# A change to a kernel

A Trainium2 kernel in raw Bass. Each change is traced through the code before it is run; then its result is given, and at the end why.

## The inputs

From the reference program:

~~~python
kernel_name = 'mk_dlrm_tower_d1_rec_r8_1a7abc'
~~~

The reference program's inputs, by name, type and shape:

~~~text
dense_ctx: float32 [512, 16]
ids: int32 [512, 39]
tbl_0: float32 [12500, 16]
tbl_1: float32 [12500, 16]
tbl_2: float32 [1250, 16]
tbl_3: float32 [1250, 16]
tbl_4: float32 [1000, 16]
tbl_5: float32 [1000, 16]
tbl_6: float32 [1250, 16]
tbl_7: float32 [125000, 16]
tbl_8: float32 [12500, 16]
tbl_9: float32 [1250, 16]
tbl_10: float32 [1250, 16]
tbl_11: float32 [1000, 16]
tbl_12: float32 [1250, 16]
tbl_13: float32 [1250, 16]
tbl_14: float32 [125000, 16]
tbl_15: float32 [1000, 16]
tbl_16: float32 [12500, 16]
tbl_17: float32 [1250, 16]
tbl_18: float32 [1250, 16]
tbl_19: float32 [125000, 16]
tbl_20: float32 [125000, 16]
tbl_21: float32 [1250, 16]
tbl_22: float32 [12500, 16]
tbl_23: float32 [12500, 16]
tbl_24: float32 [125000, 16]
tbl_25: float32 [12500, 16]
tbl_26: float32 [12500, 16]
tbl_27: float32 [12500, 16]
tbl_28: float32 [1250, 16]
tbl_29: float32 [125000, 16]
tbl_30: float32 [12500, 16]
tbl_31: float32 [125000, 16]
tbl_32: float32 [1000, 16]
tbl_33: float32 [1000, 16]
tbl_34: float32 [125000, 16]
tbl_35: float32 [1250, 16]
tbl_36: float32 [125000, 16]
tbl_37: float32 [125000, 16]
tbl_38: float32 [12500, 16]
W_top1: float32 [400, 512]
b_top1: float32 [512]
W_top2: float32 [512, 256]
b_top2: float32 [256]
W_top3: float32 [256, 1]
L0_rec_W0: float32 [128, 1521]
L0_rec_b0: float32 [128]
L0_rec_W1: float32 [128, 4992]
L0_rec_b1: float32 [128]
L0_rec_W2: float32 [128, 4992]
L0_rec_b2: float32 [128]
~~~

## The kernel

This version passes the check below.

~~~python
from contextlib import ExitStack
import numpy as np
import concourse.bass as bass
from concourse import mybir
F32 = mybir.dt.float32
F32R = mybir.dt.float32r
I32 = mybir.dt.int32
U32 = mybir.dt.uint32
ALU = mybir.AluOpType
ACT = mybir.ActivationFunctionType
AX = mybir.AxisListType
P = 128
B, F, D, H = 512, 39, 16, 128
FI, FO = 4, -(-F // 4)
FP = FI * FO
F1 = F + 1
CB = P // FI
COLS = CB * D
CHUNKS = B // CB
GB = P // D
GROUPS = CB // GB
R0 = F + 1
K0 = 3 * R0
T0 = (F // 2 + 1 + 2) // 3
COPIES = -(-(2 * R0 + F + 3 * T0) // F)
HID1, HID2, DENSE = 512, 256, 16
XT = 4
W1_PARTS = 3
C_FI, C_B, C_MASK = 0, FI, FI + CB
C_ID = C_MASK + GB
C_ALL = C_ID + P
JB = 4
OWNERS = "ADADAADADA"
BLOCKS = len(OWNERS)
HALF = BLOCKS // 2
NA, ND = OWNERS.count("A"), OWNERS.count("D")
NA0, ND0 = OWNERS[:HALF].count("A"), OWNERS[:HALF].count("D")
YA, YD = 4, 2
assert NA * GROUPS % YA == 0 and ND * GROUPS % YD == 0 and JB * BLOCKS >= F > JB * (BLOCKS - 1)
CHAINS = 2
STEPS = JB * ND
S_HALF = JB * NA0
S_CHAIN = F - STEPS
S_SUM = S_CHAIN + CHAINS
SLOTS = S_SUM + 1
L0_TILES, L0_PRODS = 4, 2
L0_AFTER = ((0, 3), (0, 8), (1, 3), (1, 8), (2, 3), (2, 8), (3, 1))
L0_AFTER_0 = ((1, 3), (1, 6), (1, 9), (2, 2), (2, 5), (2, 8), (3, 1))
LAY_AFTER, X0T_AFTER, G_AFTER = (0, 1), (1, 1), 6
DIAG_AFTER = {0: 0, 2: 1, 4: 2, 6: 3}
def lay_group(prev):
    return 0 if prev else 1
def fields_of(q):
    return range(JB * q, min(JB * q + JB, F))
def slot_of(q):
    return JB * OWNERS[:q].count("A")
def uses_before(i, ring, x):
    if i >= ring:
        return T0 * x + i - ring + 1
    return 0 if isinstance(x, int) and x == 0 else T0 * (x - 1) + range(i, T0, ring)[-1] + 1
def wait_done(engine, semaphore, count):
    if not (isinstance(count, int) and count <= 0):
        engine.wait_ge(semaphore, count)
def build(nc, a):
    ctx = ExitStack()
    with ctx:
        def sb(name, shape, dt=F32):
            return ctx.enter_context(nc.sbuf_tensor(name, shape, dt))
        def ps(name, shape=(P, 512), dt=F32):
            return ctx.enter_context(nc.psum_tensor(name, list(shape), dt))
        def sem(name):
            return ctx.enter_context(nc.semaphore(name))
        const = sb("const", [P, C_ALL])
        rows = sb("rows", [P, CHUNKS, FO], I32)
        first_row = sb("first_row", [P, FO], I32)
        emb = sb("emb", [P, 2, FO * D])
        wide = sb("wide", [P, D, FP])
        x0 = sb("x0", [FP, COLS])
        x0t = sb("x0t", [P, XT, GROUPS * F1])
        w0 = sb("w0", [K0, T0, H])
        w1h = sb("w1h", [P, F * H], F32R)
        w1l = sb("w1l", [P, F * H], F32R)
        w2 = sb("w2", [P, F, H])
        x0a = sb("x0a", [K0, COLS])
        tiles = sb("tiles", [K0, L0_TILES, COLS])
        prod0 = sb("prod0", [K0, L0_PRODS, COLS])
        x1 = sb("x1", [P, COLS])
        x1h = sb("x1h", [P, COLS], F32R)
        x1l = sb("x1l", [P, COLS], F32R)
        prods = sb("prods", [P, H, SLOTS])
        b1 = sb("b1", [P, H])
        chain = sb("chain", [P, CHAINS, H])
        x2t = sb("x2t", [P, GROUPS, H])
        diag = sb("diag", [P, 2, GB, F1])
        gram = sb("gram", [P, F1, B])
        z = sb("z", [P, 2, B])
        wt3 = sb("wt3", [P, HID2 // P])
        bias = sb("bias", [P, 2])
        bias2d = sb("bias2d", [P, 1])
        bt1 = sb("bt1", [P, HID1 // P])
        bt2 = sb("bt2", [P, HID2 // P])
        y = sb("y", [1, B])
        w0ab = gram[0:K0, 0:4, :].rearrange("p j b -> p (j b)")[:, 0:2 * T0 * H].rearrange("p (i n) -> p i n", i=2)
        after = prods[:, :, :].rearrange("p h s -> p (h s)")
        assert SLOTS * H >= 2 * HID1 + HID1 // P * HID2
        wt1 = after[:, 0:2 * HID1].rearrange("p (i n) -> p i n", i=2)
        wt2 = after[:, 2 * HID1:2 * HID1 + HID1 // P * HID2].rearrange("p (i n) -> p i n", i=HID1 // P)
        wt1_0, wt1d, dense = x1[:, :], x0a[0:DENSE, :], tiles[0:DENSE, 0, :]
        h1, h2 = gram[:, 0:4, :], gram[:, 4:6, :]
        scratch = nc.dram_tensor("x0_rows", (CHUNKS, COPIES * F, COLS), F32, kind="Internal").ap()
        acc0, misc = ps("acc0"), ps("misc")
        ya = [ps(f"ya{i}") for i in range(YA)]
        yd = [ps(f"yd{i}") for i in range(YD)]
        ids_in, const_in, w0_in, w1_in, w2_in = (sem(n) for n in ("ids_in", "const_in", "w0_in", "w1_in", "w2_in"))
        bias_in, mlp0_in, mlp_in, out_done = sem("bias_in"), sem("mlp0_in"), sem("mlp_in"), sem("out_done")
        gathered = [sem(f"gathered{i}") for i in range(2)]
        tile_in = [sem(f"tile_in{i}") for i in range(L0_TILES)]
        bias2d_ready = sem("bias2d_ready")
        w0_ready = sem("w0_ready")
        w1h_ready, w1_split = sem("w1h_ready"), sem("w1_split")
        rows_ready = sem("rows_ready")
        ones_ready = sem("ones_ready")
        wide_ready = sem("wide_ready")
        lay_done, x0_ready = sem("lay_done"), sem("x0_ready")
        scratch_in = sem("scratch_in")
        x0a_in = sem("x0a_in")
        prod0_ready, l0_done = sem("prod0_ready"), sem("l0_done")
        x1_ready = sem("x1_ready")
        x1h_front, x1h_back = sem("x1h_front"), sem("x1h_back")
        x1_front, x1_back = sem("x1_front"), sem("x1_back")
        z_sums = sem("z_sums")
        ya_ready, yd_ready = sem("ya_ready"), sem("yd_ready")
        ya_used, yd_used = sem("ya_used"), sem("yd_used")
        sums_done = sem("sums_done")
        x0t_done, x0t_ready = sem("x0t_done"), sem("x0t_ready")
        diag_ready = sem("diag_ready")
        g_done, g_ready = sem("g_done"), sem("g_ready")
        tail_mm, tail_act = sem("tail_mm"), sem("tail_act")
        FRONT, BACK = slice(0, (GROUPS - 1) * P), slice((GROUPS - 1) * P, COLS)
        def chunk_rows(c):
            return scratch[bass.ds(c, 1), :, :].rearrange("c r n -> (c r) n")
        def turned(c):
            return x0t[:, bass.ds(c & (XT - 1), 1), :].rearrange("p c n -> p (c n)")
        def w1_part(i):
            return slice(i * F // W1_PARTS * H, (i + 1) * F // W1_PARTS * H)
        def multiply0(engine, x, i):
            if i == 0:
                engine.wait_ge(x0a_in, 3 * 16 * (x + 1))
            slot = i % L0_TILES
            engine.wait_ge(tile_in[slot], 16 * (x * len(range(slot, T0, L0_TILES)) + i // L0_TILES + 1))
            wait_done(engine, l0_done, uses_before(i, L0_PRODS, x))
            engine.tensor_tensor(prod0[:, i % L0_PRODS, :], tiles[:, slot, :], x0a[:, :],
                                 ALU.mult).then_inc(prod0_ready, 1)
        hid, hid2 = (acc0, ya[0], ya[1], ya[2]), (yd[1], ya[3])
        block = ctx.enter_context(nc.Block())
        @block.sync
        def _(sp):
            def load_layer0(x):
                ready, free = 16 * (x + 1), T0 * x
                if not isinstance(x, int):
                    free = sp.to_reg(free)
                sp.wait_ge(scratch_in, ready)
                wait_done(sp, prod0_ready, free)
                for u in range(3):
                    sp.dma_start(x0a[u * R0:(u + 1) * R0, :], chunk_rows(x)[0:R0, :]).then_inc(x0a_in, 16)
                for i in range(T0):
                    wait_done(sp, prod0_ready, uses_before(i, L0_TILES, x))
                    sp.dma_start(tiles[:, i % L0_TILES, :],
                                 chunk_rows(x)[3 * i:3 * i + K0, :]).then_inc(tile_in[i % L0_TILES], 16)
            sp.dma_start(rows[:, :, :], a["ids"]).then_inc(ids_in, 16)
            sp.dma_start(first_row[:, :], a["first_row"]).then_inc(ids_in, 16)
            sp.dma_start(const[:, :], a["const"]).then_inc(const_in, 16)
            sp.dma_start(w0ab, a["w0ab"]).then_inc(w0_in, 16)
            for i, name in enumerate(("b0", "b2")):
                sp.dma_start(bias[:, i:i + 1], a[name].rearrange("(p o) -> p o", o=1)).then_inc(bias_in, 16)
            sp.dma_start(b1[:, :], a["b1"].rearrange("(o h) -> o h", o=1).to_broadcast([P, H])
                         ).then_inc(bias_in, 16)
            sp.dma_start(w2[:, :, :], a["w1"]).then_inc(w1_in, 16)
            load_layer0(0)
            load_layer0(1)
            sp.wait_ge(w1_split, W1_PARTS)
            sp.dma_start(w2[:, :, :], a["w2"]).then_inc(w2_in, 16)
            with sp.Fori(2, CHUNKS) as x:
                load_layer0(x)
            sp.dma_start(wt3[:, :], a["w_top3"]).then_inc(mlp_in, 16)
            sp.dma_start(bt1[:, :], a["b_top1"]).then_inc(mlp_in, 16)
            sp.dma_start(bt2[:, :], a["b_top2"]).then_inc(mlp_in, 16)
            sp.wait_ge(prod0_ready, T0 * CHUNKS)
            sp.dma_start(wt1d, a["W_top1"][3 * H:, :]).then_inc(mlp0_in, 16)
            sp.dma_start(dense, a["dense_t"]).then_inc(mlp0_in, 16)
            sp.wait_ge(x1_back, CHUNKS)
            sp.wait_ge(z_sums, CHUNKS)
            sp.dma_start(wt1_0, a["W_top1"][0:H, :]).then_inc(mlp0_in, 16)
            sp.wait_ge(sums_done, 2 * GROUPS * CHUNKS)
            sp.dma_start(wt1, a["W_top1"][H:3 * H, :].rearrange("(i p) n -> p i n", p=P)).then_inc(mlp_in, 16)
            sp.dma_start(wt2, a["W_top2"].rearrange("(i p) n -> p i n", p=P)).then_inc(mlp_in, 16)
            sp.wait_ge(tail_act, 8)
            sp.dma_start(a["out"].rearrange("b o -> o b"), y[:, :]).then_inc(out_done, 16)
            sp.wait_ge(out_done, 16)
        @block.gpsimd
        def _(pool):
            def gather(c, fo_range):
                wait_done(pool, wide_ready, c - 1)
                for fo in fo_range:
                    pool.indirect_dma_start(
                        emb[:, c % 2, fo * D:(fo + 1) * D], None, a["tables"],
                        bass.IndirectOffsetOnAxis(ap=rows[:, c, fo:fo + 1].bitcast(U32), axis=0),
                    ).then_inc(gathered[c % 2], 16)
            def widen(c):
                pool.wait_ge(gathered[c % 2], 16 * FO * (c // 2 + 1))
                if c:
                    pool.wait_ge(lay_done, c)
                e = emb[:, c % 2, :].rearrange("p (f d o) -> p d f o", d=D, o=1).to_broadcast([P, D, FO, FI])
                mask = const[:, C_FI:C_FI + FI].rearrange("p (d f o) -> p d f o", d=1, f=1)
                pool.tensor_tensor(wide[:, :, :].rearrange("p d (f o) -> p d f o", o=FI), e,
                                   mask.to_broadcast([P, D, FO, FI]), ALU.mult).then_inc(wide_ready, 1)
            def block_diagonal(c, g):
                n = GROUPS * c + g
                pool.wait_ge(x0t_ready, c + 1)
                wait_done(pool, g_done, n - 1)
                row = x0t[:, c % XT, g * F1:(g + 1) * F1].rearrange("p (o j) -> p o j", o=1)
                mask = const[:, C_MASK:C_MASK + GB].rearrange("p (b o) -> p b o", o=1)
                pool.tensor_tensor(diag[:, n % 2, :, :], row.to_broadcast([P, GB, F1]),
                                   mask.to_broadcast([P, GB, F1]), ALU.mult).then_inc(diag_ready, 1)
            pool.wait_ge(ids_in, 2 * 16)
            base = first_row[:, :].rearrange("p (o f) -> p o f", o=1).to_broadcast([P, CHUNKS, FO])
            pool.tensor_tensor(rows[:, :, :], rows[:, :, :], base, ALU.add).then_inc(rows_ready, 1)
            pool.wait_ge(rows_ready, 1)
            gather(0, range(FO))
            gather(1, range(1))
            pool.memset(x0t[:, :, :].rearrange("p c (g j) -> p (c g) j", j=F1)[:, :, F:F1], 1.0).then_inc(ones_ready, 1)
            pool.wait_ge(const_in, 16)
            pool.wait_ge(ones_ready, 1)
            widen(0)
            gather(1, range(1, FO))
            gather(2, range(2))
            widen(1)
            gather(2, range(2, FO))
            for c in range(CHUNKS):
                if c + 2 < CHUNKS:
                    widen(c + 2)
                for i in range(T0):
                    if c + 1 < CHUNKS:
                        multiply0(pool, c + 1, i)
                    if i in DIAG_AFTER:
                        block_diagonal(c, DIAG_AFTER[i])
                    if c + 3 < CHUNKS and 2 * i < FO:
                        gather(c + 3, range(2 * i, 2 * i + 2))
        @block.tensor
        def _(pe):
            def lay_out(c):
                pe.wait_ge(wide_ready, c + 1)
                for d in range(D):
                    mm = pe.matmul(misc[0:FP, d * CB:(d + 1) * CB], wide[:, d, :], const[:, C_B:C_B + CB],
                                   start=True, stop=True)
                mm.then_inc(lay_done, 1)
            def turn_x0(c):
                for g in range(GROUPS):
                    mm = pe.transpose(misc[:, g * F:(g + 1) * F], x0[0:F, g * P:(g + 1) * P],
                                      const[0:F, C_ID:C_ID + F])
                mm.then_inc(x0t_done, 1)
            def layer0(x, i):
                pe.wait_ge(prod0_ready, T0 * x + i + 1)
                if i == 0:
                    wait_done(pe, x1_ready, x)
                pe.matmul(acc0[:, :], w0[:, i, :], prod0[:, i % L0_PRODS, :],
                          start=(i == 0), stop=(i == T0 - 1)).then_inc(l0_done, 1)
            def gram_group(n, g):
                pe.wait_ge(sums_done, 2 * n + 2)
                pe.wait_ge(diag_ready, n + 1)
                wait_done(pe, g_ready, n)
                pe.matmul(misc[:, 0:GB * F1], x2t[:, g, :],
                          diag[:, g % 2, :, :].rearrange("p b j -> p (b j)"),
                          start=True, stop=True).then_inc(g_done, 1)
            def layer1_block(n, g, q):
                k = OWNERS[:q].count(OWNERS[q])
                if OWNERS[q] == "A":
                    out, ready = ya[(NA * g + k) % YA], ya_ready
                    wait_done(pe, ya_used, NA * n + k - YA + 1)
                else:
                    out, ready = yd[(ND * g + k) % YD], yd_ready
                    wait_done(pe, yd_used, JB * (ND * n + k - YD + 1))
                fields = fields_of(q)
                cols = slice(fields[0] * H, (fields[-1] + 1) * H)
                xs, out = slice(g * P, (g + 1) * P), out[:, 0:len(fields) * H]
                pe.matmul(out, x1h[:, xs], w1h[:, cols], start=True, stop=False)
                pe.matmul(out, x1h[:, xs], w1l[:, cols], start=False, stop=False)
                pe.matmul(out, x1l[:, xs], w1h[:, cols], start=False, stop=True).then_inc(ready, 1)
            def chunk(c, prev, nxt, lay):
                l0_after, late = L0_AFTER if prev else L0_AFTER_0, lay_group(prev)
                lay_after = LAY_AFTER[0] + late, LAY_AFTER[1]
                x0t_after = X0T_AFTER[0] + late, X0T_AFTER[1]
                for g in range(GROUPS):
                    if g == 0:
                        pe.wait_ge(x1_front, c + 1)
                    if g == GROUPS - 1:
                        pe.wait_ge(x1_back, c + 1)
                    for q in range(BLOCKS):
                        if lay and (g, q) == x0t_after:
                            pe.wait_ge(x0_ready, c + 3)
                            wait_done(pe, g_ready, GROUPS * c + late)
                        layer1_block(GROUPS * c + g, g, q)
                        if nxt and (g, q) in l0_after:
                            layer0(c + 1, l0_after.index((g, q)))
                        if lay and (g, q) == lay_after:
                            pe.wait_ge(x0t_ready, c + 2)
                            wait_done(pe, g_ready, GROUPS * c + late - 1)
                            lay_out(c + 2)
                        if lay and (g, q) == x0t_after:
                            turn_x0(c + 2)
                        if q == G_AFTER and (g or prev):
                            if lay and late <= g < late + 2:
                                pe.wait_ge((x0_ready, x0t_ready)[g - late], c + 3)
                            gram_group(GROUPS * c + g - 1, (g - 1) % GROUPS)
            pe.wait_ge(const_in, 16)
            lay_out(0)
            pe.wait_ge(x0_ready, 1)
            turn_x0(0)
            pe.wait_ge(w0_ready, 1)
            for i in range(T0):
                layer0(0, i)
            pe.wait_ge(x0t_ready, 1)
            lay_out(1)
            pe.wait_ge(x0_ready, 2)
            turn_x0(1)
            pe.wait_ge(w1_split, W1_PARTS)
            chunk(0, False, True, True)
            with pe.Fori(1, CHUNKS - 2) as c:
                chunk(c, True, True, True)
            chunk(CHUNKS - 2, True, True, False)
            chunk(CHUNKS - 1, True, False, False)
            def hidden1_early(m):
                cols = slice(m * P, (m + 1) * P)
                pe.matmul(hid[m][:, :], wt1_0[:, cols], z[:, 0, :], start=True, stop=False)
                pe.matmul(hid[m][:, :], wt1d[:, cols], dense, start=False, stop=False)
            pe.wait_ge(mlp0_in, 3 * 16)
            pe.wait_ge(z_sums, CHUNKS)
            hidden1_early(0)
            pe.wait_ge(ya_used, NA * GROUPS * CHUNKS - 2)
            hidden1_early(1)
            pe.wait_ge(ya_used, NA * GROUPS * CHUNKS)
            hidden1_early(2)
            hidden1_early(3)
            gram_group(GROUPS * CHUNKS - 1, GROUPS - 1)
            l2 = yd[0]
            pe.wait_ge(w2_in, 16)
            pe.wait_ge(g_ready, GROUPS * CHUNKS)
            for j in range(F):
                mm = pe.matmul(l2[:, :], w2[:, j, :], gram[:, j, :], start=(j == 0), stop=(j == F - 1))
            mm.then_inc(tail_mm, 1)
            pe.wait_ge(mlp_in, 5 * 16)
            for m, out in enumerate(hid):
                pe.matmul(out[:, :], wt1[:, 0, m * P:(m + 1) * P], gram[:, F, :], start=False, stop=False)
            pe.wait_ge(tail_act, 1)
            for m, out in enumerate(hid):
                pe.matmul(out[:, :], wt1[:, 1, m * P:(m + 1) * P], z[:, 1, :],
                          start=False, stop=True).then_inc(tail_mm, 1)
            for i in range(HID1 // P):
                pe.wait_ge(tail_act, 2 + i)
                for m, out in enumerate(hid2):
                    mm = pe.matmul(out[:, :], wt2[:, i, m * P:(m + 1) * P], h1[:, i, :],
                                   start=(i == 0), stop=(i == HID1 // P - 1))
                    if i == HID1 // P - 1:
                        mm.then_inc(tail_mm, 1)
            for i in range(HID2 // P):
                pe.wait_ge(tail_act, 6 + i)
                mm = pe.matmul(l2[0:1, :], wt3[:, i:i + 1], h2[:, i, :],
                               start=(i == 0), stop=(i == HID2 // P - 1))
            mm.then_inc(tail_mm, 1)
        @block.vector
        def _(dve):
            def multiply_add(c, g, q):
                n, k = GROUPS * c + g, OWNERS[:q].count("D")
                dve.wait_ge(yd_ready, ND * n + k + 1)
                for i, j in enumerate(fields_of(q)):
                    step = JB * k + i
                    wait_done(dve, yd_used, STEPS * n + step - CHAINS + 1)
                    product = yd[(ND * g + k) % YD][:, i * H:(i + 1) * H]
                    x = turned(c)[:, g * F1 + j:g * F1 + j + 1]
                    run = chain[:, step % CHAINS, :]
                    if step == STEPS - CHAINS:
                        wait_done(dve, sums_done, 2 * n)
                    out = run if step < STEPS - CHAINS else prods[:, :, S_CHAIN + step % CHAINS]
                    if step == 1:
                        dve.tensor_scalar(out, product, x, None, ALU.mult).then_inc(yd_used, 1)
                    else:
                        dve.scalar_tensor_tensor(out, product, x, run if step else b1[:, :],
                                                 ALU.mult, ALU.add).then_inc(yd_used, 1)
            def sum_half(c, g, half):
                n = GROUPS * c + g
                dve.wait_ge(ya_used, NA * n + (NA if half else NA0))
                if half:
                    dve.wait_ge(yd_used, STEPS * (n + 1))
                    dve.wait_ge(sums_done, 2 * n + 1)
                    wait_done(dve, g_done, n - GROUPS + 1)
                    src, out = prods[:, :, S_HALF:SLOTS], x2t[:, g, :]
                else:
                    wait_done(dve, sums_done, 2 * n)
                    src, out = prods[:, :, 0:S_HALF], prods[:, :, S_SUM]
                dve.tensor_reduce(out, src, AX.X, ALU.add).then_inc(sums_done, 1)
            def split_x1(c, cols, high, done):
                dve.wait_ge(high, c + 1)
                dve.tensor_tensor(x1l[:, cols], x1[:, cols], x1h[:, cols].bitcast(F32),
                                  ALU.subtract).then_inc(done, 1)
            def sum_dims(c):
                dve.tensor_reduce(z[:, 0, bass.ds(c * CB, CB)].rearrange("p (g b) -> p g b", g=GROUPS),
                                  x1[:, :].rearrange("p (g d b) -> p g b d", g=GROUPS, d=D), AX.X,
                                  ALU.add).then_inc(z_sums, 1)
            def chunk(c, prev, nxt):
                for g in range(GROUPS):
                    for half in range(2):
                        own = [q for q in range(half * HALF, (half + 1) * HALF) if OWNERS[q] == "D"]
                        for q in own:
                            multiply_add(c, g, q)
                            if q != own[0]:
                                continue
                            if nxt and (g, half) == (GROUPS - 1, 1):
                                split_x1(c + 1, FRONT, x1h_front, x1_front)
                            if (g, half) == (0, 0):
                                split_x1(c, BACK, x1h_back, x1_back)
                            if half:
                                sum_half(c, g, 0)
                            elif g:
                                sum_half(c, g - 1, 1)
                            elif prev:
                                sum_half(c - 1, GROUPS - 1, 1)
                            if (g, half) == (1, 0):
                                sum_dims(c)
            dve.wait_ge(w0_in, 16)
            dve.tensor_tensor(w0[:, :, :].rearrange("p s h -> p (s h)"), w0ab[:, 0], w0ab[:, 1],
                              ALU.add).then_inc(w0_ready, 1)
            w1 = w2[:, :, :].rearrange("p j h -> p (j h)")
            for i in range(W1_PARTS):
                dve.wait_ge(w1h_ready, i + 1)
                dve.tensor_tensor(w1l[:, w1_part(i)], w1[:, w1_part(i)], w1h[:, w1_part(i)].bitcast(F32),
                                  ALU.subtract).then_inc(w1_split, 1)
            for i in range(T0):
                multiply0(dve, 0, i)
            dve.wait_ge(bias_in, 3 * 16)
            split_x1(0, FRONT, x1h_front, x1_front)
            chunk(0, False, True)
            with dve.Fori(1, CHUNKS - 1) as c:
                chunk(c, True, True)
            chunk(CHUNKS - 1, True, False)
            sum_half(CHUNKS - 1, GROUPS - 1, 1)
        @block.scalar
        def _(act):
            def evacuate_layout(c):
                act.wait_ge(lay_done, c + 1)
                wait_done(act, x0t_done, c)
                wait_done(act, scratch_in, 16 * c)
                act.activation(x0[:, :].rearrange("p (g d b) -> p g d b", g=GROUPS, d=D),
                               misc[0:FP, :].rearrange("p (d g b) -> p g d b", d=D, b=GB),
                               ACT.Copy).then_inc(x0_ready, 1)
                act.wait_ge(x0_ready, c + 1)
                act.dma_start(chunk_rows(c).rearrange("(u j) n -> j u n", u=COPIES),
                              x0[0:F, :].rearrange("p (u n) -> p u n", u=1).to_broadcast([F, COPIES, COLS]),
                              ).then_inc(scratch_in, 16)
            def evacuate_x0t(c):
                act.wait_ge(x0t_done, c + 1)
                act.activation(turned(c).rearrange("p (g j) -> p g j", j=F1)[:, :, 0:F],
                               misc[:, 0:GROUPS * F].rearrange("p (g j) -> p g j", j=F),
                               ACT.Copy).then_inc(x0t_ready, 1)
            def evacuate_x1(c):
                act.wait_ge(l0_done, T0 * (c + 1))
                wait_done(act, z_sums, c)
                act.activation(x1[:, :], acc0[:, :], ACT.Identity, bias=bias[:, 0:1]).then_inc(x1_ready, 1)
                act.wait_ge(x1_ready, c + 1)
                act.activation(x1h[:, FRONT], x1[:, FRONT], ACT.Copy).then_inc(x1h_front, 1)
            def split_back(c):
                wait_done(act, ya_ready, NA * GROUPS * c)
                act.activation(x1h[:, BACK], x1[:, BACK], ACT.Copy).then_inc(x1h_back, 1)
            def evacuate_gram(n):
                act.wait_ge(g_done, n + 1)
                act.activation(gram[:, :, bass.ds(n * GB, GB)],
                               misc[:, 0:GB * F1].rearrange("p (b j) -> p j b", b=GB),
                               ACT.Copy).then_inc(g_ready, 1)
            def multiply(c, g, q):
                n, k = GROUPS * c + g, OWNERS[:q].count("A")
                act.wait_ge(ya_ready, NA * n + k + 1)
                if k in (0, NA0):
                    wait_done(act, sums_done, 2 * n + (1 if k else 0) - 1)
                for i, j in enumerate(fields_of(q)):
                    mm = act.activation(prods[:, :, slot_of(q) + i], ya[(NA * g + k) % YA][:, i * H:(i + 1) * H], ACT.Copy,
                                        scale=turned(c)[:, g * F1 + j:g * F1 + j + 1])
                mm.then_inc(ya_used, 1)
            def chunk(c, prev, nxt, lay):
                split_back(c)
                for g in range(GROUPS):
                    for q in range(BLOCKS):
                        if OWNERS[q] == "A":
                            multiply(c, g, q)
                        if lay and (g, q) == (LAY_AFTER[0] + lay_group(prev), LAY_AFTER[1] + 2):
                            evacuate_layout(c + 2)
                        if lay and (g, q) == (X0T_AFTER[0] + lay_group(prev), X0T_AFTER[1] + 2):
                            evacuate_x0t(c + 2)
                        if q == G_AFTER + 1 and (g or prev):
                            evacuate_gram(GROUPS * c + g - 1)
                        if nxt and (g, q) == (L0_AFTER[-1][0], L0_AFTER[-1][1] - 1):
                            evacuate_x1(c + 1)
            act.wait_ge(bias_in, 3 * 16)
            act.mul(bias2d[:, :], bias[:, 1:2], float(D)).then_inc(bias2d_ready, 1)
            evacuate_layout(0)
            evacuate_x0t(0)
            act.wait_ge(w1_in, 16)
            w1 = w2[:, :, :].rearrange("p j h -> p (j h)")
            for i in range(W1_PARTS):
                act.activation(w1h[:, w1_part(i)], w1[:, w1_part(i)], ACT.Copy).then_inc(w1h_ready, 1)
            evacuate_x1(0)
            evacuate_layout(1)
            evacuate_x0t(1)
            chunk(0, False, True, True)
            with act.Fori(1, CHUNKS - 2) as c:
                chunk(c, True, True, True)
            chunk(CHUNKS - 2, True, True, False)
            chunk(CHUNKS - 1, True, False, False)
            evacuate_gram(GROUPS * CHUNKS - 1)
            act.wait_ge(tail_mm, 1)
            act.wait_ge(bias2d_ready, 1)
            act.activation(z[:, 1, :], yd[0][:, :], ACT.Identity, bias=bias2d[:, 0:1]).then_inc(tail_act, 1)
            act.wait_ge(mlp_in, 5 * 16)
            for m, src in enumerate(hid):
                act.wait_ge(tail_mm, 2 + m)
                act.activation(h1[:, m, :], src[:, :], ACT.Relu, bias=bt1[:, m:m + 1]).then_inc(tail_act, 1)
            for m, src in enumerate(hid2):
                act.wait_ge(tail_mm, 6 + m)
                act.activation(h2[:, m, :], src[:, :], ACT.Relu, bias=bt2[:, m:m + 1]).then_inc(tail_act, 1)
            act.wait_ge(tail_mm, 8)
            act.activation(y[:, :], yd[0][0:1, :], ACT.Copy).then_inc(tail_act, 1)
def constants():
    pack = np.zeros((P, C_ALL), np.float32)
    for row in range(P):
        pack[row, C_FI + row // CB] = 1.0
        pack[row, C_B + row % CB] = 1.0
        pack[row, C_MASK + row % GB] = 1.0
        pack[row, C_ID + row] = 1.0
    return pack
def layer0_layout(w):
    w = w.reshape(H, F, F)
    pair = np.zeros((K0, 2, T0, H), np.float32)
    i = np.arange(F)
    for tile in range(T0):
        for u in range(3):
            shift = 3 * tile + u
            if shift > F // 2:
                continue
            pair[R0 * u:R0 * u + F, 0, tile] = w[:, i, (i + shift) % F].T
            if shift:
                pair[R0 * u:R0 * u + F, 1, tile] = w[:, (i + shift) % F, i].T
    return pair.reshape(K0, 2, T0 * H)
def kernel(**inputs):
    import concourse.bacc as bacc
    from concourse.bass_utils import run_bass_kernel_spmd
    def host(name):
        return np.ascontiguousarray(np.asarray(inputs[name]))
    tables = [host(f"tbl_{f}") for f in range(F)]
    starts = np.cumsum([0] + [len(t) for t in tables])
    field = np.minimum(np.arange(FP), F - 1).reshape(FO, FI)
    arrays = {
        "tables": np.concatenate(tables),
        "ids": host("ids").reshape(CHUNKS, CB, F)[:, :, field].transpose(3, 1, 0, 2).reshape(P, CHUNKS, FO),
        "first_row": np.repeat(starts[field.T].astype(np.int32), CB, axis=0),
        "const": constants(),
        "w0ab": layer0_layout(host("L0_rec_W0")),
        "w1": host("L0_rec_W1").reshape(H, F, H).transpose(2, 1, 0),
        "w2": host("L0_rec_W2").reshape(H, F, H).transpose(2, 1, 0),
        "b0": host("L0_rec_b0"), "b1": host("L0_rec_b1"), "b2": host("L0_rec_b2"),
        "W_top1": host("W_top1"), "W_top2": host("W_top2"),
        "dense_t": host("dense_ctx").T,
        "w_top3": host("W_top3").reshape(HID2 // P, P).T,
        "b_top1": host("b_top1").reshape(HID1 // P, P).T,
        "b_top2": host("b_top2").reshape(HID2 // P, P).T,
    }
    nc = bacc.Bacc("TRN2", target_bir_lowering=False, num_devices=1)
    aps = {}
    for name in arrays:
        arrays[name] = np.ascontiguousarray(arrays[name])
        aps[name] = nc.dram_tensor(f"in_{name}", arrays[name].shape, mybir.dt.from_np(arrays[name].dtype),
                                   kind="ExternalInput").ap()
    aps["out"] = nc.dram_tensor("out_y", (B, 1), F32, kind="ExternalOutput").ap()
    build(nc, aps)
    r = run_bass_kernel_spmd(nc, [{f"in_{n}": v for n, v in arrays.items()}], core_ids=[0])
    return r.results[0]["out_y"]
~~~

## The check

Each version is built for the chip and then run in the instruction-level simulator with its race detector on. The run must end, and the outputs must be finite and agree with the reference within bounds. A version can fail by a data race, a semaphore race, a deadlock, NaN or inf, wrong values, a read of memory that it has not written, or a refusal by the build. The simulator fills memory that was never written with NaN and refuses most reads of bytes that still belong to an earlier tile.

## Change 1, to the kernel above

~~~diff
--- before.py
+++ after.py
@@ -23,6 +23,7 @@
 K0 = 3 * R0
 T0 = (F // 2 + 1 + 2) // 3
 COPIES = -(-(2 * R0 + F + 3 * T0) // F)
+TURNS = -(-(K0 + 3 * (T0 - 1)) // F)
 HID1, HID2, DENSE = 512, 256, 16
 XT = 4
 W1_PARTS = 3
@@ -46,7 +47,9 @@
 L0_TILES, L0_PRODS = 4, 2
 L0_AFTER = ((0, 3), (0, 8), (1, 3), (1, 8), (2, 3), (2, 8), (3, 1))
 L0_AFTER_0 = ((1, 3), (1, 6), (1, 9), (2, 2), (2, 5), (2, 8), (3, 1))
-LAY_AFTER, X0T_AFTER, G_AFTER = (0, 1), (1, 1), 6
+L0_REST = {3: (0,), 4: (1,), 5: (2,), 6: (3,), 7: (4,), 8: (5, 6)}
+LAY_1, X0T_1 = 6, 9
+LAY_AFTER, X0T_AFTER, G_AFTER = (1, 1), (2, 1), 6
 DIAG_AFTER = {0: 0, 2: 1, 4: 2, 6: 3}
 def lay_group(prev):
     return 0 if prev else 1
@@ -101,6 +104,10 @@
         bt2 = sb("bt2", [P, HID2 // P])
         y = sb("y", [1, B])
         w0ab = gram[0:K0, 0:4, :].rearrange("p j b -> p (j b)")[:, 0:2 * T0 * H].rearrange("p (i n) -> p i n", i=2)
+        x0w, x0w_a = gram[:, 8, 0:TURNS * F], gram[:, 9, 0:K0]
+        assert FP == R0
+        first_a = gram[0:K0, 10, 0:P]
+        first_prods = gram[0:K0, 12:14, :].rearrange("p j b -> p (j b)")[:, 0:T0 * P].rearrange("p (i n) -> p i n", i=T0)
         after = prods[:, :, :].rearrange("p h s -> p (h s)")
         assert SLOTS * H >= 2 * HID1 + HID1 // P * HID2
         wt1 = after[:, 0:2 * HID1].rearrange("p (i n) -> p i n", i=2)
@@ -111,7 +118,11 @@
         acc0, misc = ps("acc0"), ps("misc")
         ya = [ps(f"ya{i}") for i in range(YA)]
         yd = [ps(f"yd{i}") for i in range(YD)]
-        ids_in, const_in, w0_in, w1_in, w2_in = (sem(n) for n in ("ids_in", "const_in", "w0_in", "w1_in", "w2_in"))
+        ids_in, const_in, w0_in, w2_in = (sem(n) for n in ("ids_in", "const_in", "w0_in", "w2_in"))
+        w1_in = [sem(f"w1_in{i}") for i in range(W1_PARTS)]
+        first_x0, first_turned, first_x0w = sem("first_x0"), sem("first_turned"), sem("first_x0w")
+        first_picked, first_a_ready, first_prod = sem("first_picked"), sem("first_a_ready"), sem("first_prod")
+        first_l0, first_x1, first_x1h, first_x1l = sem("first_l0"), sem("first_x1"), sem("first_x1h"), sem("first_x1l")
         bias_in, mlp0_in, mlp_in, out_done = sem("bias_in"), sem("mlp0_in"), sem("mlp_in"), sem("out_done")
         gathered = [sem(f"gathered{i}") for i in range(2)]
         tile_in = [sem(f"tile_in{i}") for i in range(L0_TILES)]
@@ -136,20 +147,25 @@
         diag_ready = sem("diag_ready")
         g_done, g_ready = sem("g_done"), sem("g_ready")
         tail_mm, tail_act = sem("tail_mm"), sem("tail_act")
+        FIRST, REST = slice(0, P), slice(P, COLS)
         FRONT, BACK = slice(0, (GROUPS - 1) * P), slice((GROUPS - 1) * P, COLS)
         def chunk_rows(c):
             return scratch[bass.ds(c, 1), :, :].rearrange("c r n -> (c r) n")
         def turned(c):
             return x0t[:, bass.ds(c & (XT - 1), 1), :].rearrange("p c n -> p (c n)")
+        w1_raw = w2[:, :, :].rearrange("p j h -> p (j h)")
         def w1_part(i):
             return slice(i * F // W1_PARTS * H, (i + 1) * F // W1_PARTS * H)
+        def layer0_cols(x):
+            return REST if isinstance(x, int) and x == 0 else slice(0, COLS)
         def multiply0(engine, x, i):
             if i == 0:
                 engine.wait_ge(x0a_in, 3 * 16 * (x + 1))
             slot = i % L0_TILES
             engine.wait_ge(tile_in[slot], 16 * (x * len(range(slot, T0, L0_TILES)) + i // L0_TILES + 1))
             wait_done(engine, l0_done, uses_before(i, L0_PRODS, x))
-            engine.tensor_tensor(prod0[:, i % L0_PRODS, :], tiles[:, slot, :], x0a[:, :],
+            cols = layer0_cols(x)
+            engine.tensor_tensor(prod0[:, i % L0_PRODS, cols], tiles[:, slot, cols], x0a[:, cols],
                                  ALU.mult).then_inc(prod0_ready, 1)
         hid, hid2 = (acc0, ya[0], ya[1], ya[2]), (yd[1], ya[3])
         block = ctx.enter_context(nc.Block())
@@ -175,7 +191,13 @@
                 sp.dma_start(bias[:, i:i + 1], a[name].rearrange("(p o) -> p o", o=1)).then_inc(bias_in, 16)
             sp.dma_start(b1[:, :], a["b1"].rearrange("(o h) -> o h", o=1).to_broadcast([P, H])
                          ).then_inc(bias_in, 16)
-            sp.dma_start(w2[:, :, :], a["w1"]).then_inc(w1_in, 16)
+            for i in range(W1_PARTS):
+                sp.dma_start(w1_raw[:, w1_part(i)], a["w1"].rearrange("p j h -> p (j h)")[:, w1_part(i)]
+                             ).then_inc(w1_in[i], 16)
+            sp.wait_ge(x0_ready, 1)
+            sp.dma_start(chunk_rows(0).rearrange("(u j) n -> j u n", u=COPIES),
+                         x0[0:F, :].rearrange("p (u n) -> p u n", u=1).to_broadcast([F, COPIES, COLS]),
+                         ).then_inc(scratch_in, 16)
             load_layer0(0)
             load_layer0(1)
             sp.wait_ge(w1_split, W1_PARTS)
@@ -235,8 +257,26 @@
             gather(1, range(1, FO))
             gather(2, range(2))
             widen(1)
-            gather(2, range(2, FO))
-            for c in range(CHUNKS):
+            gather(2, range(2, 6))
+            multiply0(pool, 1, 0)
+            gather(2, range(6, 8))
+            multiply0(pool, 1, 1)
+            block_diagonal(0, 0)
+            gather(2, range(8, FO))
+            multiply0(pool, 1, 2)
+            multiply0(pool, 1, 3)
+            widen(2)
+            block_diagonal(0, 1)
+            multiply0(pool, 1, 4)
+            gather(3, range(1))
+            multiply0(pool, 1, 5)
+            gather(3, range(1, 2))
+            multiply0(pool, 1, 6)
+            block_diagonal(0, 2)
+            gather(3, range(2, 6))
+            block_diagonal(0, 3)
+            gather(3, range(6, FO))
+            for c in range(1, CHUNKS):
                 if c + 2 < CHUNKS:
                     widen(c + 2)
                 for i in range(T0):
@@ -263,7 +303,8 @@
                 pe.wait_ge(prod0_ready, T0 * x + i + 1)
                 if i == 0:
                     wait_done(pe, x1_ready, x)
-                pe.matmul(acc0[:, :], w0[:, i, :], prod0[:, i % L0_PRODS, :],
+                cols = layer0_cols(x)
+                pe.matmul(acc0[:, cols], w0[:, i, :], prod0[:, i % L0_PRODS, cols],
                           start=(i == 0), stop=(i == T0 - 1)).then_inc(l0_done, 1)
             def gram_group(n, g):
                 pe.wait_ge(sums_done, 2 * n + 2)
@@ -290,8 +331,8 @@
                 l0_after, late = L0_AFTER if prev else L0_AFTER_0, lay_group(prev)
                 lay_after = LAY_AFTER[0] + late, LAY_AFTER[1]
                 x0t_after = X0T_AFTER[0] + late, X0T_AFTER[1]
-                for g in range(GROUPS):
-                    if g == 0:
+                for g in range(0 if prev else 1, GROUPS):
+                    if g == (0 if prev else 1):
                         pe.wait_ge(x1_front, c + 1)
                     if g == GROUPS - 1:
                         pe.wait_ge(x1_back, c + 1)
@@ -308,22 +349,44 @@
                             lay_out(c + 2)
                         if lay and (g, q) == x0t_after:
                             turn_x0(c + 2)
-                        if q == G_AFTER and (g or prev):
+                        if q == G_AFTER:
                             if lay and late <= g < late + 2:
                                 pe.wait_ge((x0_ready, x0t_ready)[g - late], c + 3)
                             gram_group(GROUPS * c + g - 1, (g - 1) % GROUPS)
+            def first_group():
+                for q in range(BLOCKS):
+                    wait_done(pe, w1_split, (fields_of(q)[-1] + 1) * W1_PARTS // F + 1 if q < BLOCKS - 1 else W1_PARTS)
+                    layer1_block(0, 0, q)
+                    for i in L0_REST.get(q, ()):
+                        if i == 0:
+                            pe.wait_ge(first_x1, 1)
+                        layer0(0, i)
+                    if q == LAY_1:
+                        pe.wait_ge(x0t_ready, 1)
+                        lay_out(1)
+                    if q == X0T_1:
+                        pe.wait_ge(x0_ready, 2)
+                        turn_x0(1)
             pe.wait_ge(const_in, 16)
             lay_out(0)
+            pe.wait_ge(first_x0, 1)
+            pe.transpose(yd[0][:, 0:FP], x0[:, FIRST], const[0:FP, C_ID:C_ID + FP]).then_inc(first_turned, 1)
+            identity = const[:, C_ID:C_ID + P]
+            pe.wait_ge(first_x0w, 1)
+            pe.transpose(yd[1][0:K0, 0:P], x0w_a, identity).then_inc(first_picked, 1)
+            pe.wait_ge(first_x0w, 2)
+            for i in range(T0):
+                pe.transpose(ya[i // 2][0:K0, i % 2 * P:(i % 2 + 1) * P], x0w[:, 3 * i:3 * i + K0],
+                             identity).then_inc(first_picked, 1)
             pe.wait_ge(x0_ready, 1)
             turn_x0(0)
             pe.wait_ge(w0_ready, 1)
             for i in range(T0):
-                layer0(0, i)
-            pe.wait_ge(x0t_ready, 1)
-            lay_out(1)
-            pe.wait_ge(x0_ready, 2)
-            turn_x0(1)
-            pe.wait_ge(w1_split, W1_PARTS)
+                pe.wait_ge(first_prod, i // 2 + 1)
+                pe.matmul(acc0[:, FIRST], w0[:, i, :], first_prods[:, i, :],
+                          start=(i == 0), stop=(i == T0 - 1)).then_inc(first_l0, 1)
+            pe.wait_ge(first_x1l, 1)
+            first_group()
             chunk(0, False, True, True)
             with pe.Fori(1, CHUNKS - 2) as c:
                 chunk(c, True, True, True)
@@ -406,8 +469,28 @@
                 dve.tensor_reduce(z[:, 0, bass.ds(c * CB, CB)].rearrange("p (g b) -> p g b", g=GROUPS),
                                   x1[:, :].rearrange("p (g d b) -> p g b d", g=GROUPS, d=D), AX.X,
                                   ALU.add).then_inc(z_sums, 1)
+            def first_products(i, n):
+                dve.wait_ge(first_picked, i + n + 1)
+                dve.tensor_tensor(first_prods[:, i:i + n, :],
+                                  ya[i // 2][0:K0, 0:n * P].rearrange("p (i n) -> p i n", i=n),
+                                  first_a.rearrange("p (i n) -> p i n", i=1).to_broadcast([K0, n, P]),
+                                  ALU.mult).then_inc(first_prod, 1)
+            def first_group():
+                multiply_add(0, 0, 1)
+                multiply0(dve, 0, 0)
+                multiply_add(0, 0, 3)
+                multiply0(dve, 0, 1)
+                multiply0(dve, 0, 2)
+                multiply_add(0, 0, 5)
+                multiply0(dve, 0, 3)
+                sum_half(0, 0, 0)
+                multiply0(dve, 0, 4)
+                multiply_add(0, 0, 8)
+                multiply0(dve, 0, 5)
+                multiply0(dve, 0, 6)
+                split_x1(0, slice(P, (GROUPS - 1) * P), x1h_front, x1_front)
             def chunk(c, prev, nxt):
-                for g in range(GROUPS):
+                for g in range(0 if prev else 1, GROUPS):
                     for half in range(2):
                         own = [q for q in range(half * HALF, (half + 1) * HALF) if OWNERS[q] == "D"]
                         for q in own:
@@ -416,7 +499,7 @@
                                 continue
                             if nxt and (g, half) == (GROUPS - 1, 1):
                                 split_x1(c + 1, FRONT, x1h_front, x1_front)
-                            if (g, half) == (0, 0):
+                            if (g, half) == (0 if prev else 1, 0):
                                 split_x1(c, BACK, x1h_back, x1_back)
                             if half:
                                 sum_half(c, g, 0)
@@ -429,15 +512,18 @@
             dve.wait_ge(w0_in, 16)
             dve.tensor_tensor(w0[:, :, :].rearrange("p s h -> p (s h)"), w0ab[:, 0], w0ab[:, 1],
                               ALU.add).then_inc(w0_ready, 1)
-            w1 = w2[:, :, :].rearrange("p j h -> p (j h)")
             for i in range(W1_PARTS):
                 dve.wait_ge(w1h_ready, i + 1)
-                dve.tensor_tensor(w1l[:, w1_part(i)], w1[:, w1_part(i)], w1h[:, w1_part(i)].bitcast(F32),
+                dve.tensor_tensor(w1l[:, w1_part(i)], w1_raw[:, w1_part(i)], w1h[:, w1_part(i)].bitcast(F32),
                                   ALU.subtract).then_inc(w1_split, 1)
-            for i in range(T0):
-                multiply0(dve, 0, i)
+            dve.wait_ge(first_a_ready, 1)
+            for i in range(0, T0, 2):
+                first_products(i, min(2, T0 - i))
+            dve.wait_ge(first_x1h, 1)
+            dve.tensor_tensor(x1l[:, FIRST], x1[:, FIRST], x1h[:, FIRST].bitcast(F32),
+                              ALU.subtract).then_inc(first_x1l, 1)
             dve.wait_ge(bias_in, 3 * 16)
-            split_x1(0, FRONT, x1h_front, x1_front)
+            first_group()
             chunk(0, False, True)
             with dve.Fori(1, CHUNKS - 1) as c:
                 chunk(c, True, True)
@@ -464,9 +550,11 @@
             def evacuate_x1(c):
                 act.wait_ge(l0_done, T0 * (c + 1))
                 wait_done(act, z_sums, c)
-                act.activation(x1[:, :], acc0[:, :], ACT.Identity, bias=bias[:, 0:1]).then_inc(x1_ready, 1)
+                cols = layer0_cols(c)
+                front = slice(cols.start, FRONT.stop)
+                act.activation(x1[:, cols], acc0[:, cols], ACT.Identity, bias=bias[:, 0:1]).then_inc(x1_ready, 1)
                 act.wait_ge(x1_ready, c + 1)
-                act.activation(x1h[:, FRONT], x1[:, FRONT], ACT.Copy).then_inc(x1h_front, 1)
+                act.activation(x1h[:, front], x1[:, front], ACT.Copy).then_inc(x1h_front, 1)
             def split_back(c):
                 wait_done(act, ya_ready, NA * GROUPS * c)
                 act.activation(x1h[:, BACK], x1[:, BACK], ACT.Copy).then_inc(x1h_back, 1)
@@ -485,8 +573,9 @@
                                         scale=turned(c)[:, g * F1 + j:g * F1 + j + 1])
                 mm.then_inc(ya_used, 1)
             def chunk(c, prev, nxt, lay):
-                split_back(c)
-                for g in range(GROUPS):
+                if prev:
+                    split_back(c)
+                for g in range(0 if prev else 1, GROUPS):
                     for q in range(BLOCKS):
                         if OWNERS[q] == "A":
                             multiply(c, g, q)
@@ -494,20 +583,41 @@
                             evacuate_layout(c + 2)
                         if lay and (g, q) == (X0T_AFTER[0] + lay_group(prev), X0T_AFTER[1] + 2):
                             evacuate_x0t(c + 2)
-                        if q == G_AFTER + 1 and (g or prev):
+                        if q == G_AFTER + 1:
                             evacuate_gram(GROUPS * c + g - 1)
                         if nxt and (g, q) == (L0_AFTER[-1][0], L0_AFTER[-1][1] - 1):
                             evacuate_x1(c + 1)
             act.wait_ge(bias_in, 3 * 16)
             act.mul(bias2d[:, :], bias[:, 1:2], float(D)).then_inc(bias2d_ready, 1)
-            evacuate_layout(0)
+            for i in range(W1_PARTS):
+                act.wait_ge(w1_in[i], 16)
+                act.activation(w1h[:, w1_part(i)], w1_raw[:, w1_part(i)], ACT.Copy).then_inc(w1h_ready, 1)
+            act.wait_ge(lay_done, 1)
+            by_group = x0[:, :].rearrange("p (g d b) -> p g d b", g=GROUPS, d=D)
+            by_dim = misc[0:FP, :].rearrange("p (d g b) -> p g d b", d=D, b=GB)
+            act.activation(by_group[:, 0], by_dim[:, 0], ACT.Copy).then_inc(first_x0, 1)
+            act.activation(by_group[:, 1:GROUPS], by_dim[:, 1:GROUPS], ACT.Copy).then_inc(x0_ready, 1)
+            act.wait_ge(first_turned, 1)
+            act.activation(x0w_a.rearrange("p (u j) -> p u j", u=3),
+                           yd[0][:, 0:R0].rearrange("p (u j) -> p u j", u=1).to_broadcast([P, 3, R0]),
+                           ACT.Copy).then_inc(first_x0w, 1)
+            act.activation(x0w.rearrange("p (u j) -> p u j", u=TURNS),
+                           yd[0][:, 0:F].rearrange("p (u j) -> p u j", u=1).to_broadcast([P, TURNS, F]),
+                           ACT.Copy).then_inc(first_x0w, 1)
+            act.wait_ge(first_picked, 1)
+            act.activation(first_a, yd[1][0:K0, 0:P], ACT.Copy).then_inc(first_a_ready, 1)
             evacuate_x0t(0)
-            act.wait_ge(w1_in, 16)
-            w1 = w2[:, :, :].rearrange("p j h -> p (j h)")
-            for i in range(W1_PARTS):
-                act.activation(w1h[:, w1_part(i)], w1[:, w1_part(i)], ACT.Copy).then_inc(w1h_ready, 1)
+            act.wait_ge(first_l0, T0)
+            act.activation(x1[:, FIRST], acc0[:, FIRST], ACT.Identity, bias=bias[:, 0:1]).then_inc(first_x1, 1)
+            act.wait_ge(first_x1, 1)
+            act.activation(x1h[:, FIRST], x1[:, FIRST], ACT.Copy).then_inc(first_x1h, 1)
+            for q in range(BLOCKS):
+                if OWNERS[q] == "A":
+                    multiply(0, 0, q)
+                if q == LAY_1 + 1:
+                    evacuate_layout(1)
             evacuate_x1(0)
-            evacuate_layout(1)
+            split_back(0)
             evacuate_x0t(1)
             chunk(0, False, True, True)
             with act.Fori(1, CHUNKS - 2) as c:
~~~

### Trace

1. The diff, hunk by hunk:
- Constants: `TURNS` = ceil(138/39) = 4; `L0_REST`; `LAY_1, X0T_1 = 6, 9`; `LAY_AFTER, X0T_AFTER` go from (0,1),(1,1) to (1,1),(2,1). `lay_group` is unchanged context.
- Views of `gram`: `x0w` (row 8), `x0w_a` (row 9), `first_a` (row 10), `first_prods` (rows 12-13).
- Semaphores: `w1_in` becomes three; ten `first_*` are added. `FIRST`, `REST`, `layer0_cols`; `multiply0` takes columns.
- SP: w1 in three DMAs; it stores chunk 0's scratch rows.
- Pool: the c = 0 trip is unrolled and reordered.
- PE: early transposes into yd[0], yd[1], ya; layer 0 of `FIRST` apart; `first_group`; `chunk(0)` starts at g = 1; the `(g or prev)` guard goes.
- DVE: `first_products`, `first_group`, `chunk(0)` from g = 1.
- ACT: w1 split first, layout in two pieces, first_x1, group 0 inline, `chunk(0)` from g = 1.

2. Do the new `gram` views fit and stay apart? `x0w` is 156 wide; the last slice is 3*6+120 = 138. `first_prods` uses 7*128 = 896 of 1024. `w0ab` occupies rows 0-3. No overlap. The first later writer is `evacuate_gram(0)`, which waits for `g_done`, a PE increment behind every PE read of these views. Closed.

3. Is the early x0 path written before it is read? ACT writes `by_group[:, 0]` and increments `first_x0`; PE then transposes `x0[:, FIRST]` (40 partitions) to yd[0][:, 0:40]. ACT copies 40 columns three times into `x0w_a` and 39 columns four times into `x0w`, with `first_x0w` reaching 1 and 2. PE waits for 1 before yd[1] and for 2 before ya. Column 39 of each run in `x0w_a` holds a repeated field 38, where `layer0_layout` leaves zero weight. Field order agrees: (40u+j+3i) mod 39 in both forms.

4. Counts on `first_picked`: one for yd[1], then seven, 8 in all. `first_products(i, n)` waits for i+n+1 = 3, 5, 7, 8, so each ya bank has both transposes complete before DVE reads it. The Trainium skill's PSUM page makes two engines in one bank and quadrant an error; here PE has moved to another bank. `first_prod` reaches 4 and PE waits for 1,1,2,2,3,3,4. Closed.

5. acc0: the `FIRST` matmuls end at `first_l0` = 7; ACT reads and increments `first_x1`; `layer0(0, 0)` with `start=True` comes after `pe.wait_ge(first_x1, 1)`. That start clears bits over the bank, but not data, and `FIRST` has already been read. Closed.

6. SP's store: `sp.wait_ge(x0_ready, 1)` follows both ACT copies. `evacuate_layout(1)` waits for `scratch_in` 16 before it overwrites x0 or issues its own store, so increments of the two stores cannot mix below 16. Closed.

7. Can `first_group` stall? OWNERS = "ADADAADADA" puts A at 0,2,4,5,7,9 and D at 1,3,6,8. PE at q=3 needs `prod0_ready` 1 (DVE after multiply_add of q=1). At q=4 and q=5 it needs 2 and 3, supplied after DVE's second block. At q=6 `yd_used` 4 is met; layer0(0,3) needs 4, given after DVE's third block and `l0_done` 1. At q=7 it needs 5, after `sum_half(0,0,0)` with `ya_used` 3 from ACT. At q=8 it needs 6 and 7, after the fourth D block. `lay_out(1)` at q=6 and ACT's `evacuate_layout(1)` after q=7 give `x0_ready` 2 for `turn_x0(1)`. It ends.

8. DVE's hard-coded list is `multiply_add(0, 0, 1)`, `3`, `5`, `8`, but OWNERS[5] is "A". With q=5, k = OWNERS[:5].count("D") = 2, the same count and bank yd[0] as block 6, so `yd_ready` 3 is met and nothing hangs. But `fields_of(5)` is 20..23, while PE filled yd[0] with fields 24..27. Chunk 0, group 0 would multiply four products by the wrong x. That is a values fault in x2 of samples 0-7, visible only if the run ends.

9. Pool's unrolled trip: gathers of 2 cover 0-1, 2-5, 6-7, 8-9 and gathers of 3 cover 0, 1, 2-5, 6-9; each has ten. `multiply0(pool, 1, 0)` waits for `l0_done` 7, given by the end of `first_group`. `multiply0(pool, 1, 3)` waits for 8, from layer0(1,0) at PE (1,3). `widen(2)` follows. No cycle here.

10. The moved `LAY_AFTER`: what do the unchanged waits in PE `chunk` assume? For `chunk(0, False, True, True)`, late = 1, so lay_after = (2,1) and x0t_after = (3,1). The guard is `if lay and late <= g < late + 2:` with `pe.wait_ge((x0_ready, x0t_ready)[g - late], c + 3)`. At g=1, q=6 this waits for `x0_ready` >= 3.

11. Who gives the third `x0_ready`? The first is ACT's second layout copy, the second `evacuate_layout(1)`, the third only `evacuate_layout(2)`. ACT issues that at (LAY_AFTER[0]+1, LAY_AFTER[1]+2) = (2,3), and it starts with `act.wait_ge(lay_done, c + 1)`, here 3. `lay_done` 3 comes from `lay_out(2)`, which PE runs at (2,1), behind its wait at (1,6). Before the change lay_after was (1,1), ahead of (1,6); now it is behind it.

12. Does PE certainly reach (1,6)? Group 1 needs `x1_front` 1, which DVE's last line of `first_group` gives after ACT's `evacuate_x1(0)`. layer0(1,0) and layer0(1,1) at (1,3) and (1,6) need `prod0_ready` 8 and 9; Pool supplies them after `l0_done` 7. Then PE stops at the `x0_ready` wait. ACT reaches `evacuate_gram(0)` at (1,7), which waits for `g_done` 1; `gram_group(0)` stands after the same PE wait. ACT therefore also stops short of (2,3). No other engine increments `x0_ready`.

13. Later chunks carry a related mismatch: with late = 0, `lay_out` at (1,1) follows the gram of group 4c-1 but waits only for `g_ready` 4c-1, where 4c would cover that evacuation of misc. It is not reached.

14. Ranking: the cycle between PE at (1,6) and `lay_out(2)` at (2,1) holds on every schedule and stops the run in chunk 0. The wrong field block of step 8 executes earlier but yields only finite wrong numbers, which the check compares after the run. The misc hazard lies beyond the stop. The forecast is a hang.

Verdict before the run: it deadlocks (chance of passing: 2 in 100).

### Result

The version deadlocked.

~~~text
DeadlockException: Deadlock detected!
simulate(): machine quiescent with 14 timeline(s) still parked — deadlock:
  Core 0: PE waits for ACT, ACT waits for PE.
  The program has branches, so an instruction said to be still to come may never run.
  Core 0: PE is stuck at I-1486 (EventSemaphore, just before kernel.py:313): x0_ready (Sem135) is 2 and must be >= 3. ACT I-3809 (Activation, kernel.py:538) would add 1, but comes 18 instructions after I-3785, where ACT is stuck; 1 more instruction would add to it.
  Cor
~~~

## Trying a fix

Steps 10 to 12 found this fault: PE's stop at `x0_ready` 2 of 3 is their wait at (1,6), and ACT I-3809 is likely `evacuate_layout(2)`. The waits must follow the moved layout; the patch also guards misc after `turn_x0(1)` and mends steps 8 and 13.

~~~diff
--- before.py
+++ after.py
@@ -340,5 +340,5 @@
                         if lay and (g, q) == x0t_after:
                             pe.wait_ge(x0_ready, c + 3)
-                            wait_done(pe, g_ready, GROUPS * c + late)
+                            wait_done(pe, g_ready, GROUPS * c + late + 1)
                         layer1_block(GROUPS * c + g, g, q)
                         if nxt and (g, q) in l0_after:
@@ -346,11 +346,11 @@
                         if lay and (g, q) == lay_after:
                             pe.wait_ge(x0t_ready, c + 2)
-                            wait_done(pe, g_ready, GROUPS * c + late - 1)
+                            wait_done(pe, g_ready, GROUPS * c + late)
                             lay_out(c + 2)
                         if lay and (g, q) == x0t_after:
                             turn_x0(c + 2)
                         if q == G_AFTER:
-                            if lay and late <= g < late + 2:
-                                pe.wait_ge((x0_ready, x0t_ready)[g - late], c + 3)
+                            if lay and late <= g < late + 3:
+                                pe.wait_ge((x0t_ready, x0_ready, x0t_ready)[g - late], c + (2, 3, 3)[g - late])
                             gram_group(GROUPS * c + g - 1, (g - 1) % GROUPS)
             def first_group():
@@ -482,5 +482,5 @@
                 multiply0(dve, 0, 1)
                 multiply0(dve, 0, 2)
-                multiply_add(0, 0, 5)
+                multiply_add(0, 0, 6)
                 multiply0(dve, 0, 3)
                 sum_half(0, 0, 0)
~~~

In chunk 0 the gram at (1,6) now waits for `x0t_ready` 2, given before ACT enters the chunk; (2,6) and (3,6) wait for the layout at (2,1) and the turn at (3,1). The `g_ready` counts cover each preceding gram, which ACT evacuates without needing the waiting work. DVE reads block 6. The main risk is a fault in later chunks or in the new start-up path that the stop hid. Chance of passing: 85 in 100.

The patched version passed the check.

The run confirms that the patched version ends with right values under the simulator; it was not run on a chip. The patch cures the fault. In later chunks only its wait for `x0t_ready` `c + 2` repeats a count that already holds, and the patch gives up neither the early start nor the moved layout. A wait for `x0t_ready` 2 before `chunk(0, False, True, True)` would also guard misc against the gram at (1, 6), but would hold back the blocks of group 1 before it as well. No run tested any hunk alone.

## Why change 1 failed

The rule, from the code, is that an in-order engine cannot get past a wait whose increment depends on its own later instruction. Before the change `lay_after` in chunk 0 was (1, 1), so `lay_out(2)` stood ahead of the wait that needed it. The change moved `lay_out(2)` to (2, 1) and left the wait for `x0_ready` 3 at (1, 6), so PE waited for ACT's `evacuate_layout(2)`, which needs that later `lay_out(2)`. The Trainium skill's hang-debugging page lists unsatisfiable semaphore waits as a cause of hangs, so a chip would hang too (not run).

The trace in hindsight. The forecast of a hang was right; steps 10 and 11 decided it.

Step 4, "each ya bank has both transposes", is false for `ya[3]`, which holds only one; the wait for 8 still covers it.

Step 7, "and `l0_done` 1", is false: `uses_before(3, 2, 0)` is 2, still met.

Step 9, "waits for 8, from layer0(1,0)", is false: `uses_before(3, 2, 1)` is 9, from `layer0(1, 1)` at (1, 6), which PE issues ahead of the wait where it stops.

Step 12, "ACT reaches `evacuate_gram(0)`", is false: `multiply(0, 1, 7)` comes first and needs `ya_ready` 11, while PE has given 10. ACT stops short of (2, 3) all the same.

Step 8's wrong block and step 13's short count are real by the code, but no run tested either alone; the patched version mends both, with `multiply_add(0, 0, 6)` and `GROUPS * c + late`. The failing run settles only the hang.

To carry over. When the position of a step in an in-order engine's loop is moved by a constant, recheck every wait whose position or count was derived from the old place, and confirm that each one's producer does not depend on a later instruction of the waiting engine.
